# Quantised FFN weights transposed by DMA from the SP queue instead of by TensorE through PSUM bank 6

A Trainium2 kernel in raw Bass, reviewed for correctness before it was run.

## The reference

~~~python
import numpy as np
import jax
import jax.numpy as jnp
def _softmax(x, axis=-1):
    return jax.nn.softmax(x, axis=axis)
def _gelu(x):
    return jax.nn.gelu(x, approximate=True)
def _silu(x):
    return jax.nn.silu(x)
def _sigmoid(x):
    return jax.nn.sigmoid(x)
def _layernorm(x, axis=-1, eps=1e-05):
    m = jnp.mean(x, axis=axis, keepdims=True)
    v = jnp.var(x, axis=axis, keepdims=True)
    return (x - m) / jnp.sqrt(v + eps)
def _scatter_add(tgt, idx, src, axis=0):
    return tgt.at[idx].add(src)
def _segment_sum(src, seg, n):
    return jax.ops.segment_sum(src, seg, n)
kernel_name = 'mk_prb_d1_jaxref_r4_5f0852'
def setup_inputs(seed: int=0):
    np.random.seed(seed)
    _w = jnp.asarray
    def _L0_attn_setup():
        import jax, jax.numpy as jnp
        import numpy as np
        HIDDEN = 1024
        NUM_HEADS = 32
        HEAD_DIM = HIDDEN // NUM_HEADS
        THRESH = 0.001
        key = jax.random.key(seed)
        ks = jax.random.split(key, 9)
        w_std = 0.02
        x = jax.random.normal(ks[0], (4, 1024, HIDDEN), dtype=jnp.float32)
        Wq = jax.random.normal(ks[1], (HIDDEN, HIDDEN), dtype=jnp.float32) * w_std
        bq = jax.random.normal(ks[2], (HIDDEN,), dtype=jnp.float32) * w_std
        Wk = jax.random.normal(ks[3], (HIDDEN, HIDDEN), dtype=jnp.float32) * w_std
        bk = jax.random.normal(ks[4], (HIDDEN,), dtype=jnp.float32) * w_std
        Wv = jax.random.normal(ks[5], (HIDDEN, HIDDEN), dtype=jnp.float32) * w_std
        bv = jax.random.normal(ks[6], (HIDDEN,), dtype=jnp.float32) * w_std
        Wo = jax.random.normal(ks[7], (HIDDEN, HIDDEN), dtype=jnp.float32) * w_std
        bo = jax.random.normal(ks[8], (HIDDEN,), dtype=jnp.float32) * w_std
        return {'x': x, 'Wq': Wq, 'bq': bq, 'Wk': Wk, 'bk': bk, 'Wv': Wv, 'bv': bv, 'Wo': Wo, 'bo': bo}
    _L0_attn_in = _L0_attn_setup()
    def _L0_ffn_setup():
        import jax, jax.numpy as jnp
        import numpy as np
        H = 1024
        I = 3584
        G = 128
        def dequant(q, s, g=G):
            O, In = q.shape
            return (q.reshape(O, In // g, g).astype(s.dtype) * s[:, :, None]).reshape(O, In)
        key = jax.random.key(seed)
        ks = jax.random.split(key, 7)
        x = jax.random.normal(ks[0], (2, 512, H), dtype=jnp.float32)
        def mk_qlinear(kq, ksc, out_d, in_d):
            q = jax.random.randint(kq, (out_d, in_d), -8, 8, dtype=jnp.int32)
            s = jax.random.uniform(ksc, (out_d, in_d // G), dtype=jnp.float32, minval=0.005, maxval=0.02)
            return (q, s)
        gate_q, gate_s = mk_qlinear(ks[1], ks[2], I, H)
        up_q, up_s = mk_qlinear(ks[3], ks[4], I, H)
        down_q, down_s = mk_qlinear(ks[5], ks[6], H, I)
        return {'x': x, 'gate_q': gate_q, 'gate_s': gate_s, 'up_q': up_q, 'up_s': up_s, 'down_q': down_q, 'down_s': down_s}
    _L0_ffn_in = _L0_ffn_setup()
    _d = {'L0_attn_x': _L0_attn_in['x'], 'L0_attn_Wq': _L0_attn_in['Wq'], 'L0_attn_bq': _L0_attn_in['bq'], 'L0_attn_Wk': _L0_attn_in['Wk'], 'L0_attn_bk': _L0_attn_in['bk'], 'L0_attn_Wv': _L0_attn_in['Wv'], 'L0_attn_bv': _L0_attn_in['bv'], 'L0_attn_Wo': _L0_attn_in['Wo'], 'L0_attn_bo': _L0_attn_in['bo'], 'L0_ffn_gate_q': _L0_ffn_in['gate_q'], 'L0_ffn_gate_s': _L0_ffn_in['gate_s'], 'L0_ffn_up_q': _L0_ffn_in['up_q'], 'L0_ffn_up_s': _L0_ffn_in['up_s'], 'L0_ffn_down_q': _L0_ffn_in['down_q'], 'L0_ffn_down_s': _L0_ffn_in['down_s']}
    _x0 = _d['L0_attn_x']
    _d['L0_attn_x'] = jax.random.normal(jax.random.fold_in(jax.random.key(seed), 1), (4, 512, 1024), dtype=_x0.dtype)
    del _x0
    return _d
def reference(L0_attn_x, L0_attn_Wq, L0_attn_bq, L0_attn_Wk, L0_attn_bk, L0_attn_Wv, L0_attn_bv, L0_attn_Wo, L0_attn_bo, L0_ffn_gate_q, L0_ffn_gate_s, L0_ffn_up_q, L0_ffn_up_s, L0_ffn_down_q, L0_ffn_down_s):
    def _L0_attn_ref(x, Wq, bq, Wk, bk, Wv, bv, Wo, bo):
        import jax, jax.numpy as jnp
        import numpy as np
        HIDDEN = 1024
        NUM_HEADS = 32
        HEAD_DIM = HIDDEN // NUM_HEADS
        THRESH = 0.001
        B, S, Hd = x.shape
        H, D = (NUM_HEADS, HEAD_DIM)
        q = (x @ Wq.T + bq).reshape(B, S, H, D)
        k = (x @ Wk.T + bk).reshape(B, S, H, D)
        v = (x @ Wv.T + bv).reshape(B, S, H, D)
        inv_sqrt_d = np.float32(1.0 / np.sqrt(D))
        scores = jnp.einsum('bshd,bsgd->bshg', q, k) * inv_sqrt_d
        scores = jnp.where(scores > THRESH, scores, -jnp.inf)
        attn = jax.nn.softmax(scores, axis=-1)
        out = jnp.einsum('bshg,bsgd->bshd', attn, v).reshape(B, S, Hd)
        return out @ Wo.T + bo
    def _L0_ffn_ref(x, gate_q, gate_s, up_q, up_s, down_q, down_s):
        import jax, jax.numpy as jnp
        import numpy as np
        H = 1024
        I = 3584
        G = 128
        def dequant(q, s, g=G):
            O, In = q.shape
            return (q.reshape(O, In // g, g).astype(s.dtype) * s[:, :, None]).reshape(O, In)
        Wg = dequant(gate_q, gate_s)
        Wu = dequant(up_q, up_s)
        Wd = dequant(down_q, down_s)
        gate_score = jax.nn.silu(jnp.einsum('bsh,ih->bsi', x, Wg))
        intermediate = gate_score * jnp.einsum('bsh,ih->bsi', x, Wu)
        return jnp.einsum('bsi,hi->bsh', intermediate, Wd)
    x = L0_attn_x
    xn = _layernorm(x, axis=-1)
    x = x + _L0_attn_ref(xn, L0_attn_Wq, L0_attn_bq, L0_attn_Wk, L0_attn_bk, L0_attn_Wv, L0_attn_bv, L0_attn_Wo, L0_attn_bo) + _L0_ffn_ref(xn, L0_ffn_gate_q, L0_ffn_gate_s, L0_ffn_up_q, L0_ffn_up_s, L0_ffn_down_q, L0_ffn_down_s)
    return x
_drawn_inputs = setup_inputs
def setup_inputs(seed=0):
    import zlib
    import numpy as np
    out = dict(_drawn_inputs(seed))
    spreads = {}
    factors = {'L0_attn_Wq': 6.413,
     'L0_attn_bq': 8.0,
     'L0_attn_Wk': 6.279,
     'L0_attn_bk': 8.0,
     'L0_attn_Wv': 4.759,
     'L0_attn_bv': 8.0,
     'L0_attn_Wo': 4.758,
     'L0_attn_bo': 38.11}
    for name, (base, spread) in spreads.items():
        noise = np.random.default_rng([zlib.crc32(name.encode()), seed]).standard_normal(out[name].shape)
        drawn = base * np.exp(spread * noise) if base else spread * noise
        out[name] = jnp.asarray(drawn.astype(out[name].dtype))
    for name, factor in factors.items():
        out[name] = (out[name] * factor).astype(out[name].dtype)
    return out
~~~

## The kernel before

This version passed the check below.

Parts that the change does not touch are left out, as marked.

~~~python
from contextlib import ExitStack
import numpy as np
import concourse.bass as bass
from concourse import mybir
F32 = mybir.dt.float32
F16 = mybir.dt.float16
I32 = mybir.dt.int32
ALU = mybir.AluOpType
ACT = mybir.ActivationFunctionType
AX_X = mybir.AxisListType.X
P = 128
HI, LO = 0, 1
BANK = 512
def build(nc, x_in, Wq, bq, Wk, bk, Wv, bv, Wo, bo, gate_q, gate_s, up_q, up_s, down_q, down_s, out):
    B, S, H = x_in.shape
    T = B * S
    KT = H // P
    DH = 32
    NH = H // DH
    TG = P // DH
    GROUPS = P // TG
    INTER = gate_q.shape[0]
    NI = INTER // P
    TT = T // P
    HALF = T // 2
    CHUNK = T // 4
    CT = CHUNK // P
    EPS = 1e-5
    THRESH = 0.001
    INV_SQRT_D = float(np.float32(1.0 / np.sqrt(DH)))
    W_SCALE = 64.0
    W_UNSCALE = 1.0 / W_SCALE
# ... lines 33 to 35 left out
    ctx_dram = nc.dram_tensor("ctx_scratch", [TT, P, 2, KT, P], F16).ap()
    xt_dram = nc.dram_tensor("xt_scratch", [TT, P, 2, KT, P], F16).ap()
    with ExitStack() as whole:
        def sem(name):
            return whole.enter_context(nc.semaphore(name))
        def sb(stack, name, shape, dt):
            return stack.enter_context(nc.sbuf_tensor(name, shape, dt))
# ... lines 43 to 45 left out
        psum = whole.enter_context(nc.psum_tensor("banks", [P, 8, BANK], F32))
# ... lines 47 to 66 left out
        LOWER = 74 * 1024
# ... lines 68 to 129 left out
        pv_done = sem("pv_done")
        pv_out = [sem("pv_out_act"), sem("pv_out_dve")]
        ctx_hi = sem("ctx_hi")
        ctx_lo = sem("ctx_lo")
        ctx_stored = sem("ctx_stored")
        scales_loaded = sem("scales_loaded")
        xt_loaded = sem("xt_loaded")
        wo_loaded = [sem(f"wo_loaded{k}") for k in range(2)]
        wo_turned = sem("wo_turned")
        wo_hi = sem("wo_hi")
        wo_lo = sem("wo_lo")
        ctx_loaded = [sem(f"ctx_loaded{k}") for k in range(2)]
        proj_done = sem("proj_done")
        proj_out = sem("proj_out")
        q_loaded = [sem(f"q_loaded{k}") for k in range(3)]
        q_conv = [sem(f"q_conv{k}") for k in range(3)]
        q_turned = [sem(f"q_turned{k}") for k in range(3)]
        q_ready = [sem(f"q_ready{k}") for k in range(3)]
        gu_done = sem("gu_done")
        gu_first = sem("gu_first")
        gu_added = sem("gu_added")
        silu_done = sem("silu_done")
        h_done = sem("h_done")
        h_hi = sem("h_hi")
        h_lo = sem("h_lo")
        down_done = sem("down_done")
        down_copied = sem("down_copied")
        down_added = sem("down_added")
        tail_done = sem("tail_done")
        tail_added = sem("tail_added")
        res_loaded = [sem(f"res_loaded{k}") for k in range(4)]
        y_stored = sem("y_stored")
        anchors = sem("anchors")
        def anchor(eng):
            eng.sem_inc(anchors, 1)
        block = whole.enter_context(nc.Block())
        GATE, UP, DOWN = 0, 1, 2
        Q, K, V = 0, 1, 2
        STEPS = [["T0"], ["T1"], ["T2"], ["T3"], ["T4"], ["T5"], ["T6", "T7"], ["S0"], ["S1"], ["S2"],
                 ["S3"], ["T8"], ["T9"], ["T10"], ["T11"], ["X"], [], [], [], ["T12"], ["T13", "V0"],
                 ["T14", "V1"], ["T15", "V2"], ["V3"]]
        QUARTERS = len(STEPS)
        STATS_AT, ROOT_AT, NORM_AT, SHIFT_AT, EXP_AT, MASK_AT, DIVIDE_AT, P_AT = 6, 8, 9, 10, 11, 12, 13, 15
        CONTEXT_AT = 2
        LAST_UNITS = (QUARTERS - 2) // 2
        def walk(eng, first, body):
            first()
            body(1)
            with eng.Fori(2, TT - 1) as i:
                body(i)
            body(TT - 1)
            body(TT)
        NEXT_NORM = 18
        def opening(weights, first_x, quarter, next_norm, next_x):
# ... lines 184 to 194 left out
        def steps_of(i, s):
            for name in STEPS[s]:
                kind, n = name[0], int(name[1:] or 0)
                if kind == "X":
                    if not isinstance(i, int) or i + 1 < TT:
                        yield kind, n
                else:
# ... lines 202 to 214 left out
        BATCH_BANK = 2
        def pair(n):
            return psum[:, 4 + 2 * n:6 + 2 * n, :].rearrange("p b c -> p (b c)")
        X_TURN = 4
# ... lines 219 to 250 left out
        def batch_dest(eng, j, m):
# ... lines 252 to 255 left out
            if m >= 12:
                return probs_t[:, (m - 12) * 8 * P:(m - 11) * 8 * P]
            return turned[:, m // 4, :].rearrange("p (t x) -> p t x", x=NH)[:, :, 8 * (m % 4):8 * (m % 4) + 8]
        def batch_source(m):
            return batch_bank(m) if m >= 12 else batch_bank(m).rearrange("p (x t) -> p t x", t=P)
        FIRST_DOWN = 20
        EARLY = 16 - FIRST_DOWN // 2
        def downs(t, idx):
            if idx % 2:
                return
            if idx >= FIRST_DOWN and has_prev(t):
                yield 1, (idx - FIRST_DOWN) // 2
            if idx < FIRST_DOWN and not (isinstance(t, int) and t < 2):
                yield 2, EARLY + idx // 2
        def downs_before(t, idx):
            if idx > FIRST_DOWN:
                return 16 * (t - 1) + (idx - FIRST_DOWN + 1) // 2
            if isinstance(t, int) and t < 2:
                return 0
            return 16 * (t - 2) + (EARLY + (idx + 1) // 2)
        def adds_to(idx):
            return idx - 2 * (1 + idx // 16)
        def has_prev(t):
            return not (isinstance(t, int) and t == 0)
        def has_next(t):
            return not (isinstance(t, int) and t == NI - 1)
        OUT = -1
        LEAD = 11
        TAIL = [(NI - 2, d) for d in range(EARLY, 16)] + [(NI - 1, d) for d in range(LEAD)]
        for d in range(LEAD, 16):
            TAIL += [(OUT, d - LEAD), (NI - 1, d)]
        TAIL += [(OUT, u) for u in range(16 - LEAD, TT)]
        def by_pool(item):
            return item[1] % 3 == (1 if item[0] == OUT else 0)
        TAIL_FROM = 16 * (NI - 2) + EARLY
        TAIL_POOL = [item for item in TAIL if by_pool(item)]
        TAIL_FAST = [item for item in TAIL if not by_pool(item)]
        def made_by(items, half):
            return 1 + max(n for n, (t, d) in enumerate(items) if t == NI - 1 and d // 8 == half)
        TURN_UP, TURN_DOWN, TURN_GATE = 5, 11, 25
        AFTER_TURN = {(TURN_UP + 1) // 2 + EARLY, (TURN_DOWN + 1) // 2 + EARLY, (TURN_GATE + 1 - FIRST_DOWN) // 2}
        def halves_of(d):
            return (1, 0) if d in AFTER_TURN else (0, 1)
        CONV_DOWN, CONV_GATE, CONV_UP = 7, 21, 27
        LAST_USE = (30, 31, 29)
        def gu_pair(n):
            return psum[:, 2 * n:2 * n + 2, :].rearrange("p b c -> p (b c)")
        def turned_weights(mat, t):
            if mat == DOWN:
                return down_t[:, :, :, :].rearrange("p a k o -> p (a k o)")[:, bass.ds((t % 2) * KT * P, KT * P)]
            return gu_t[:, mat, :, :].rearrange("p k o -> p (k o)")
        h_flat = h_parts.rearrange("p a b c d -> p (a b c d)")
        def h_part(t, half, part):
            return h_flat[:, bass.ds((t % 2) * (4 * HALF) + (half * 2 + part) * HALF, HALF)]
        def tiles(eng, body):
            body(0)
            body(1)
            with eng.Fori(2, NI - 1) as t:
                body(t)
            body(NI - 1)
        @block.tensor
        def _(pe):
            mm, turn = nc.tensor.matmul, nc.tensor.transpose
            pe.wait_ge(const_ready, 2)
            def weights(w):
# ... lines 321 to 328 left out
                for k in range(KT):
                    last = turn(weight_pair(w)[:, k * P:(k + 1) * P], w_rows[:, w % 4, k * P:(k + 1) * P],
                                ident32[:])
                last.then_inc(w_turned, 1)
            def turn_x(i):
                pe.wait_ge(xn_ready, i + 1)
                if isinstance(i, int) and i == 0:
                    pe.wait_ge(w_hi, X_TURN - 2)
                    pe.wait_ge(w_lo, X_TURN - 2)
                elif isinstance(i, int) and i == 1:
                    pe.wait_ge(w_hi, 3 * KT - 2)
                    pe.wait_ge(w_lo, 3 * KT - 2)
                else:
                    pe.wait_ge(s_out, (i - 2) * 4 + 3)
                for k in range(KT):
                    last = turn(x_pair(i)[:, k * P:(k + 1) * P], x_tile[:, k * P:(k + 1) * P], ident32[:])
                last.then_inc(x_turned, 1)
            def project(i, s):
# ... lines 347 to 371 left out
            def scores(j, k):
                if k == 0:
                    pe.wait_ge(batch_out[0], j * 8 + 4)
                    pe.wait_ge(batch_out[1], j * 8 + 4)
                    wait_pos(pe, pv_out[0], j * 4)
                    wait_pos(pe, pv_out[1], j * 4)
                elif k >= 2:
                    pe.wait_ge(s_out, j * 4 + (k - 1))
# ... lines 380 to 384 left out
            def head_products(j, k):
# ... lines 386 to 389 left out
                elif k == 1:
# ... lines 391 to 393 left out
                    else:
                        pe.wait_ge(x_lo, min(j + 3, TT))
                        pe.wait_ge(x_hi, min(j + 3, TT))
                else:
                    pe.wait_ge(pv_out[0], j * 4 + (k - 1))
                    pe.wait_ge(pv_out[1], j * 4 + (k - 1))
                pe.wait_ge(batch_out[k % 2], j * 8 + (6 + k // 2 + 1))
                for n in range(8):
# ... lines 402 to 409 left out
            def turn_wo(n2):
                n, half = n2 // 2, n2 % 2
                pe.wait_ge(wo_loaded[n % 2], 16 * (n // 2 + 1))
                if n2 == 0:
                    pe.wait_ge(unit_copied, TT * 6)
                else:
                    pe.wait_ge(wo_hi, n2)
                    pe.wait_ge(wo_lo, n2)
                for k in range(4):
                    last = turn(psum[:, 1, k * P:(k + 1) * P],
                                wo_rows[:, n % 2, (4 * half + k) * P:(4 * half + k + 1) * P], ident32[:])
                last.then_inc(wo_turned, 1)
            def output_unit(n, ks):
# ... lines 423 to 431 left out
                for k in ks:
                    for m, (wp, cp) in enumerate(((HI, HI), (HI, LO), (LO, HI))):
                        last = mm(psum[:, output_bank(n), :], wo_t[:, wp, k, ho * P:(ho + 1) * P],
                                  ctx_t[c % 2][:, :, cp, k, :], start=(k == 0 and m == 0),
                                  stop=(k == KT - 1 and m == 2))
                if ks[-1] == KT - 1:
                    last.then_inc(proj_done, 1)
            def tile_2(i):
                for s in range(QUARTERS):
# ... lines 441 to 443 left out
                        if s < 2 * KT:
                            turn_wo(s)
                        if s >= 2:
                            output_unit(s // 2 - 1, range(4 * (s % 2), 4 * (s % 2) + 4))
                    for kind, n in steps_of(i, s):
                        if kind == "X":
                            turn_x(i + 1)
                        elif kind == "T":
                            batch(i - 1, n)
                        elif kind == "S":
                            scores(i - 1, n)
                        else:
                            head_products(i - 1, n)
            walk(pe, lambda: opening(weights, lambda: turn_x(0), first_quarter, lambda: None,
                             lambda: turn_x(1)), tile_2)
            def turn_q(mat, t, downs_made):
                pe.wait_ge(q_conv[mat], t + 1)
                wait_pos(pe, down_copied, 2 * downs_made - 1)
                bank = psum[:, 6, :].bitcast(F16)
                for k in range(KT):
                    last = turn(bank[:, k * P:(k + 1) * P], q_16[:, mat, k * P:(k + 1) * P], ident16[:])
                last.then_inc(q_turned[mat], 1)
            for n in range(LAST_UNITS, 4 * KT):
                if n == 4 * KT - 1:
                    pe.wait_ge(pv_out[0], TT * 4)
                    pe.wait_ge(pv_out[1], TT * 4)
                    turn_q(GATE, 0, 0)
                    pe.wait_ge(q_ready[GATE], 1)
                    turn_q(UP, 0, 0)
                output_unit(n, range(KT))
            def gate_up(t, idx):
                mat, g, half = idx // 16, idx // 2 % 8, idx % 2
                if idx in (0, 16):
                    pe.wait_ge(q_ready[mat], t + 1)
                if idx >= 3 or has_prev(t):
                    tile_of, before = (t, idx - 3) if idx >= 3 else (t - 1, LAST_USE[idx])
                    if before // 2 % 8:
                        pe.wait_ge(gu_added, tile_of * 28 + (adds_to(before) + 1))
                    else:
                        pe.wait_ge(gu_first, tile_of * 4 + (2 * (before // 16) + before % 2 + 1))
                for c in range(2):
                    for part in (HI, LO):
                        last = mm(psum[:, 2 * (idx % 3) + c, :], gu_t[:, mat, g, :],
                                  xt[:, (2 * half + c) * CT:(2 * half + c + 1) * CT, part, g, :],
                                  start=(part == HI), stop=(part == LO))
                last.then_inc(gu_done, 1)
            def down_operands(t, d):
                if d == 0:
                    pe.wait_ge(q_ready[DOWN], t + 1)
                if d % 8 == 0:
                    pe.wait_ge(h_lo, t * 2 + (d // 8 + 1))
            def down_half(bank, t, d, c):
                half, ho = d // 8, d % 8
                weights = down_t[:, :, :, :].rearrange("p a k o -> p (a k o)")
                for part in (HI, LO):
                    at = (t % 2) * (4 * HALF) + ((half * 2 + part) * HALF + c * BANK)
                    last = mm(psum[:, bank, :], weights[:, bass.ds((t % 2) * (KT * P) + ho * P, P)],
                              h_flat[:, bass.ds(at, BANK)], start=(part == HI), stop=(part == LO))
                return last
            def down(t, d, n, order, order_before, turned=None):
                down_operands(t, d)
                for c in order:
                    wait_pos(pe, down_copied, 2 * n + (order_before.index(c) - 1))
                    if c == 0 and turned:
                        pe.wait_ge(q_ready[turned[0]], turned[1])
                    down_half(6 + c, t, d, c).then_inc(down_done, 1)
            pe.wait_ge(proj_out, 4 * KT)
            pe.wait_ge(xt_loaded, 4 * 16)
            def tile(t):
                for idx in range(32):
                    gate_up(t, idx)
                    for back, d in downs(t, idx):
                        turned = {TURN_UP + 1: (UP, t + 1), TURN_DOWN + 1: (DOWN, t)}.get(idx)
                        if idx == TURN_GATE + 1 and has_next(t):
                            turned = (GATE, t + 2)
                        down(t - back, d, 16 * (t - back) + d, halves_of(d), halves_of((d - 1) % 16), turned)
                    if idx == TURN_UP and has_prev(t):
                        turn_q(UP, t, downs_before(t, idx))
                    if idx == TURN_DOWN and has_prev(t):
                        if isinstance(t, int) and t == 1:
                            pe.wait_ge(q_ready[UP], t + 1)
                        turn_q(DOWN, t - 1, downs_before(t, idx))
                    if idx == TURN_GATE and has_next(t):
                        turn_q(GATE, t + 1, downs_before(t, idx))
            tiles(pe, tile)
            turn_q(DOWN, NI - 1, TAIL_FROM)
            pe.wait_ge(q_ready[DOWN], NI)
            fast = slow = 0
            def turn_out(u, pair_at, done, halves):
                for k in range(KT):
                    last = turn(psum[:, pair_at + k // 4, (k % 4) * P:(k % 4 + 1) * P],
                                acc[:, u // 8, k, (u % 8) * P:(u % 8 + 1) * P], ident32[:])
                    if k == KT - 1 or (halves and k == KT // 2 - 1):
                        last.then_inc(done, 1)
            for t, d in TAIL:
                pool_n = TAIL_FROM + slow
                if t == OUT and d % 8 == 0:
                    pe.wait_ge(down_added, 2 + TAIL_FROM + made_by(TAIL_POOL, d // 8))
                    pe.wait_ge(tail_added, made_by(TAIL_FAST, d // 8))
                if by_pool((t, d)):
                    if t == OUT:
                        pe.wait_ge(down_copied, 2 * pool_n)
                        turn_out(d, 6, down_done, True)
                    else:
                        down(t, d, pool_n, (0, 1), (0, 1))
                    slow += 1
                else:
                    if fast < 3:
                        pe.wait_ge(gu_added, (NI - 1) * 28 + adds_to(LAST_USE[fast]) + 1)
                    else:
                        pe.wait_ge(tail_added, fast - 2)
# ... lines 555 to 562 left out
        def _(act):
            run = nc.scalar.activation
            def weights(w):
                act.wait_ge(w_turned, w + 1)
                run(wt[:, w // KT, HI, :, (w % KT) * P:(w % KT + 1) * P],
                    weight_pair(w).rearrange("p (k r) -> p k r", r=P), ACT.Copy,
                    scale=W_SCALE).then_inc(w_hi, 1)
            def root(i):
                act.wait_ge(ln_var, i + 1)
                run(ln_small[:, 3:4], ln_small[:, 2:3], ACT.Sqrt).then_inc(ln_std, 1)
            def x_part(i):
                act.wait_ge(x_turned, i + 1)
                wait_pos(act, xt_stored, i * 16 - 16)
                wait_pos(act, unit_done, i * 6 - 6)
                flat = xt_tile[:, :, :].rearrange("p a b -> p (a b)")
                run(flat[:, bass.ds((i % 2) * (2 * KT * P), KT * P)], x_pair(i), ACT.Copy).then_inc(x_hi, 1)
            def unit_part(i, u):
                act.wait_ge(unit_copied, i * 6 + (u + 1))
                if not isinstance(i, int) or i:
                    act.wait_ge(batch_done, i * 16 + (4 * (u // 2) - 12))
                dst, src = stack_view(u, HI), unit_view(u)
# ... lines 584 to 586 left out
            def batch_copy(j, m):
                act.wait_ge(batch_done, j * 16 + (m + 1))
                dst = batch_dest(act, j, m)
                run(dst, batch_source(m), ACT.Copy).then_inc(batch_out[0], 1)
            def scores_out(j, k):
                act.wait_ge(s_done, j * 4 + (k + 1))
# ... lines 593 to 599 left out
            def exponentials(j):
                act.wait_ge(shifted, j + 1)
                run(p_c[:], p_c[:], ACT.Exp).then_inc(exp_done, 1)
            def prob_hi(j, q):
                if q == 0:
# ... lines 605 to 609 left out
            def context_hi(j):
                act.wait_ge(pv_out[0], j * 4 + 4)
                act.wait_ge(pv_out[1], j * 4 + 4)
                wait_pos(act, ctx_stored, j * 16)
                run(ctx_parts[:, HI, :, :], ctx_32[:], ACT.Copy).then_inc(ctx_hi, 1)
            def head_copies(j, k):
                act.wait_ge(pv_done, j * 4 + (k + 1))
                if k == 0:
                    wait_pos(act, ctx_lo, j)
                block_copies(j, k, (0, 1), lambda d, s: run(d, s, ACT.Copy), pv_out[0])
            def wo_part(n2):
                act.wait_ge(wo_turned, n2 + 1)
                if n2 == 0:
                    act.wait_ge(unit_done, 6 * TT)
                run(wo_half(HI, n2), wo_bank(), ACT.Copy, scale=W_SCALE).then_inc(wo_hi, 1)
            def output_out(n):
                c, ho = n // KT, n % KT
                act.wait_ge(proj_done, n + 1)
                run(acc[:, c // 2, ho, (c % 2) * CHUNK:(c % 2 + 1) * CHUNK], psum[:, output_bank(n), :], ACT.Identity,
                    bias=bias_o[:, ho:ho + 1], scale=W_UNSCALE).then_inc(proj_out, 1)
            def tile_2(i):
                for s in range(QUARTERS):
                    if s == CONTEXT_AT and not (isinstance(i, int) and i == 1):
                        context_hi(i - 2)
                    if not projects(i):
                        if s < 2 * KT:
                            wo_part(s)
                        if s > 2 and s % 2:
                            output_out(s // 2 - 1)
                    for kind, n in steps_of(i, s):
# ... lines 640 to 645 left out
                        elif kind == "V":
                            head_copies(i - 1, n)
                    if s == ROOT_AT and (not isinstance(i, int) or i + 1 < TT):
                        root(i + 1)
                    if s == EXP_AT:
# ... lines 651 to 653 left out
                            prob_hi(i - 1, q)
                    if s % 4 == 3 and projects(i):
                        unit_part(i, s // 4)
                if not projects(i):
                    context_hi(i - 1)
            root(0)
            def first_quarter(s):
                if s % 4 == 0 and s:
                    unit_part(0, s // 4 - 1)
                if s == QUARTERS - 1:
                    unit_part(0, 5)
            walk(act, lambda: opening(weights, lambda: x_part(0), first_quarter, lambda: root(1),
                              lambda: x_part(1)), tile_2)
            def conv(mat, t):
                act.wait_ge(q_loaded[mat], t * 16 + 16)
                wait_pos(act, q_turned[mat], t)
                run(q_16[:, mat, :], q_raw[:, mat, :], ACT.Copy).then_inc(q_conv[mat], 1)
            def keep(mat, t):
                act.wait_ge(q_turned[mat], t + 1)
                if mat == GATE:
                    wait_pos(act, gu_done, t * 32 - 16)
                if mat == UP:
                    wait_pos(act, gu_done, t * 32)
                if mat == DOWN:
                    wait_pos(act, down_done, t * 32 - 32)
                run(turned_weights(mat, t), psum[:, 6, :].bitcast(F16), ACT.Copy)\
                    .then_inc(q_ready[mat], 1)
            act.wait_ge(xt_stored, 16 * TT)
            act.wait_ge(ctx_lo, TT)
            for n in range(LAST_UNITS, 4 * KT):
                if n == 4 * KT - 4:
                    conv(GATE, 0)
                    conv(UP, 0)
                if n == 4 * KT - 1:
                    keep(GATE, 0)
                    keep(UP, 0)
                output_out(n)
            act.wait_ge(scales_loaded, 3 * 16)
            def first_group(t, mat, half):
                acc_of, scale = (g_acc, gate_scale) if mat == GATE else (u_acc, up_scale)
                act.wait_ge(gu_done, t * 32 + (16 * mat + half + 1))
                if mat == UP:
                    wait_pos(act, h_done, t * 2 + (half - 1))
                else:
                    wait_pos(act, silu_done, t * 2 + (half - 1))
                anchor(act)
                run(acc_of[:, half, :], gu_pair((16 * mat + half) % 3), ACT.Copy,
                    scale=scale[:, :, :].rearrange("p t k -> p (t k)")[:, bass.ds(t * KT, 1)]).then_inc(gu_first, 1)
            def silu(t, half):
                act.wait_ge(gu_added, t * 28 + (12 + half + 1))
                wait_pos(act, h_lo, t * 2 + (half - 1))
                wait_pos(act, h_hi, t * 2 + (half - 1))
                run(h_sb[:, half, :], g_acc[:, half, :], ACT.Silu).then_inc(silu_done, 1)
            def hidden_hi(t, half):
                act.wait_ge(h_done, t * 2 + (half + 1))
                run(h_part(t, half, HI), h_sb[:, half, :], ACT.Copy).then_inc(h_hi, 1)
            def down_copy(t, d, n, order):
                scale = 1.0
                if not (isinstance(t, int) and t == OUT):
                    scale = down_scale[:, :, :].rearrange("p h t -> p (h t)")[:, bass.ds(t + (d % 8) * NI, 1)]
                act.wait_ge(down_added, n + 1)
                buffer = (n if isinstance(n, int) else d) % 2
                for m, c in enumerate(order):
                    act.wait_ge(down_done, 2 * n + (m + 1))
                    anchor(act)
                    run(down_tmp[:, buffer, c * BANK:(c + 1) * BANK], psum[:, 6 + c, :], ACT.Copy, scale=scale)\
                        .then_inc(down_copied, 1)
            def tile(t):
                for idx in range(32):
                    if idx in (0, 1, 16, 17):
                        first_group(t, idx // 16, idx % 2)
                    for back, d in downs(t, idx):
                        down_copy(t - back, d, 16 * (t - back) + d, halves_of(d))
                    if idx == TURN_UP and has_prev(t):
                        keep(UP, t)
                    if idx == CONV_DOWN and has_prev(t):
                        conv(DOWN, t - 1)
                    if idx == TURN_DOWN and has_prev(t):
                        keep(DOWN, t - 1)
                    if idx in (9, 13) and has_prev(t):
                        hidden_hi(t - 1, (idx - 9) // 4)
                    if idx in (19, 23):
                        silu(t, (idx - 19) // 4)
                    if idx == CONV_GATE and has_next(t):
                        conv(GATE, t + 1)
                    if idx == TURN_GATE and has_next(t):
                        keep(GATE, t + 1)
                    if idx == CONV_UP and has_next(t):
                        conv(UP, t + 1)
            tiles(act, tile)
            conv(DOWN, NI - 1)
            keep(DOWN, NI - 1)
            hidden_hi(NI - 1, 0)
            hidden_hi(NI - 1, 1)
            for n, (t, d) in enumerate(TAIL_POOL):
                down_copy(t, d, TAIL_FROM + n, (0, 1))
        @block.vector
        def _(dve):
            v = nc.vector
            def layer_stats(i):
                dve.wait_ge(x_loaded, i * 16 + 16)
                for c in range(2):
                    v.bn_stats(stats[:, c, :], x_tile[:, c * 512:(c + 1) * 512]).then_inc(ln_stats, 1)
                dve.wait_ge(ln_stats, i * 2 + 2)
                anchor(dve)
                v.bn_aggr(ln_small[:, 0:2], stats[:, :, :]).then_inc(ln_mv, 1)
                dve.wait_ge(ln_mv, i + 1)
                v.tensor_scalar(ln_small[:, 2:3], ln_small[:, 1:2], EPS, None, ALU.add).then_inc(ln_var, 1)
            def layer_norm(i):
                dve.wait_ge(ln_std, i + 1)
# ... lines 764 to 779 left out
            def unit_copy(i, u):
                dve.wait_ge(unit_done, i * 6 + (u + 1))
                wait_pos(dve, unit_lo, i * 6 + (u - 1))
                v.scalar_tensor_tensor(out=unit32[:, u % 2, :], in0=psum[:, u % 2, :], scalar=W_UNSCALE,
                                       in1=bias_qkv[:, u // 2, (u % 2) * BANK:(u % 2 + 1) * BANK],
                                       op0=ALU.mult, op1=ALU.add).then_inc(unit_copied, 1)
# ... lines 786 to 856 left out
            def add_group(t, idx):
                mat, g, half = idx // 16, idx // 2 % 8, idx % 2
                acc_of, scale = (g_acc, gate_scale) if mat == GATE else (u_acc, up_scale)
                before = 14 * mat + 2 * (g - 1) + half
                dve.wait_ge(gu_done, t * 32 + (idx + 1))
                if g == 1:
                    dve.wait_ge(gu_first, t * 4 + (2 * mat + half + 1))
# ... lines 864 to 873 left out
            def hidden_lo(t, half):
                dve.wait_ge(h_hi, t * 2 + (half + 1))
                v.tensor_tensor(h_part(t, half, LO), h_sb[:, half, :], h_part(t, half, HI), ALU.subtract)\
                    .then_inc(h_lo, 1)
            def tile(t):
                if has_prev(t):
                    hidden(t - 1, 0)
# ... lines 881 to 888 left out
            hidden(NI - 1, 1)
            dve.wait_ge(down_added, 2 + TAIL_FROM)
            for n, (t, d) in enumerate(TAIL_FAST):
                if n in (0, 2):
# ... lines 893 to 905 left out
        def _(pool):
            g = nc.gpsimd
            g.memset(ident32[:], 0.0).then_inc(const_mem, 1)
            g.memset(ident16[:], 0.0).then_inc(const_mem, 1)
            pool.wait_ge(const_mem, 2)
            for m in (ident32, ident16):
# ... lines 912 to 943 left out
            def add_down(at, half, ho):
                pool.wait_ge(down_copied, at * 2 + 2)
                pool.wait_ge(down_added, at + 1)
                buffer = (at if isinstance(at, int) else 8 * half + ho) % 2
# ... lines 948 to 954 left out
            for n, (t, d) in enumerate(TAIL_POOL):
                at = TAIL_FROM + n
                if t == OUT:
                    pool.wait_ge(down_copied, at * 2 + 2)
                    pool.wait_ge(res_loaded[d // 4], 16)
                    g.tensor_tensor(x_res[:, d, :], x_res[:, d, :], down_tmp[:, at % 2, :], ALU.add)\
# ... lines 961 to 964 left out
        def _(sp):
# ... lines 966 to 992 left out
            def store_context(j):
                sp.wait_ge(ctx_lo, j + 1)
                anchor(sp)
                sp.dma_start(ctx_dram.rearrange("t p a k c -> t p (a k c)")[bass.ds(j, 1), :, :]
                             .rearrange("t p c -> (t p) c"),
# ... lines 998 to 1006 left out
            def tile_2(i):
                if not isinstance(i, int) or i + 1 < TT:
                    load_x(i + 1)
                    store_xt(i + 1)
                if not projects(i):
                    for n in range(2, KT):
                        load_wo(n)
                    sp.wait_ge(unit_done, 6 * TT)
                    load_context(1)
                if isinstance(i, int) and i == TT - 1:
                    sp.wait_ge(unit_done, 6 * (TT - 1) + 2)
                    load_wo(0)
                    load_wo(1)
# ... lines 1020 to 1022 left out
            walk(sp, lambda: store_xt(1), tile_2)
            sp.wait_ge(ctx_stored, 16 * TT)
            sp.wait_ge(xt_stored, 16 * TT)
            sp.wait_ge(pv_done, 4 * TT)
            for dst, s_in in ((gate_scale, gate_s), (up_scale, up_s)):
                sp.dma_start(dst[:], s_in.rearrange("(t p) g -> p t g", p=P)).then_inc(scales_loaded, 16)
# ... lines 1029 to 1032 left out
                    load_context(c + 2)
                sp.dma_start(xt[:, c * CT:(c + 1) * CT, :, :, :].rearrange("p t a k c -> p t (a k c)"),
                             xt_dram[c * CT:(c + 1) * CT].rearrange("t p a k c -> p t (a k c)"))\
                    .then_inc(xt_loaded, 16)
            sp.wait_ge(proj_done, 3 * KT)
            def load_q(mat, t):
                wait_pos(sp, q_conv[mat], t)
                anchor(sp)
                if mat == DOWN:
                    sp.dma_start(q_raw[:, DOWN, :].rearrange("p (h i) -> p h i", i=P),
                                 down_q[:, bass.ds(t * P, P)].rearrange("(h p) i -> p h i", p=P))\
                        .then_inc(q_loaded[mat], 16)
                else:
                    src = gate_q if mat == GATE else up_q
                    sp.dma_start(q_raw[:, mat, :], src[bass.ds(t * P, P), :]).then_inc(q_loaded[mat], 16)
            for mat in (GATE, UP, DOWN):
                load_q(mat, 0)
            with sp.Fori(1, NI) as t:
                for mat in (GATE, UP, DOWN):
                    load_q(mat, t)
            sp.wait_ge(gu_done, NI * 32)
            for c in range(4):
                sp.dma_start(x_res[:, 4 * c:4 * c + 4, :],
                             x_rows[4 * c * P:4 * (c + 1) * P, :].rearrange("(t p) h -> p t h", p=P))\
                    .then_inc(res_loaded[c], 16)
            for u in range(TT):
                if by_pool((OUT, u)):
                    sp.wait_ge(down_added, 2 + TAIL_FROM + TAIL_POOL.index((OUT, u)) + 1)
                else:
                    sp.wait_ge(tail_added, TAIL_FAST.index((OUT, u)) + 1)
                sp.dma_start(out_rows[u * P:(u + 1) * P, :], x_res[:, u, :]).then_inc(y_stored, 16)
            sp.wait_ge(y_stored, 16 * TT)
_INS = ["L0_attn_x", "L0_attn_Wq", "L0_attn_bq", "L0_attn_Wk", "L0_attn_bk", "L0_attn_Wv", "L0_attn_bv",
        "L0_attn_Wo", "L0_attn_bo", "L0_ffn_gate_q", "L0_ffn_gate_s", "L0_ffn_up_q", "L0_ffn_up_s",
        "L0_ffn_down_q", "L0_ffn_down_s"]
_OUTS = [((4, 512, 1024), "float32")]
def kernel(**inputs):
    import numpy as _np
    import concourse.bacc as _bacc
    from concourse import mybir as _mybir
    from concourse.bass_utils import run_bass_kernel_spmd as _run
    nc = _bacc.Bacc("TRN2", target_bir_lowering=False, num_devices=1)
    arrays, args = {}, []
    for name in _INS:
        a = _np.ascontiguousarray(inputs[name])
        arrays[f"in_{name}_dram"] = a
        args.append(nc.dram_tensor(f"in_{name}_dram", a.shape, _mybir.dt.from_np(a.dtype), kind="ExternalInput").ap())
    for i, (shape, dtype) in enumerate(_OUTS):
        dt = _mybir.dt.from_np(_np.dtype(dtype))
        args.append(nc.dram_tensor(f"out_{i}_dram", shape, dt, kind="ExternalOutput").ap())
# ... lines 1083 to 1087 left out
~~~

## The change

Each tile of gate, up and down weights is loaded as int32, converted to fp16 by ScalarE, and now transposed from `q_16` straight into `gu_t` or `down_t` with `sp.dma_start_transpose`. This removes eight TensorE transposes and one ScalarE evacuation per weight tile, and inside TensorE's `tile(t)` PSUM bank 6 is left to the down products alone. `q_ready` now counts 16 per transpose and also tells ScalarE that `q_16` may be overwritten. The SP program becomes a software pipeline that interleaves loads for tile t+1 with the transposes.

~~~diff
--- before.py
+++ after.py
@@ -142,9 +142,8 @@
         proj_done = sem("proj_done")
         proj_out = sem("proj_out")
         q_loaded = [sem(f"q_loaded{k}") for k in range(3)]
         q_conv = [sem(f"q_conv{k}") for k in range(3)]
-        q_turned = [sem(f"q_turned{k}") for k in range(3)]
         q_ready = [sem(f"q_ready{k}") for k in range(3)]
         gu_done = sem("gu_done")
         gu_first = sem("gu_first")
         gu_added = sem("gu_added")
@@ -291,12 +290,10 @@
         TAIL_POOL = [item for item in TAIL if by_pool(item)]
         TAIL_FAST = [item for item in TAIL if not by_pool(item)]
         def made_by(items, half):
             return 1 + max(n for n, (t, d) in enumerate(items) if t == NI - 1 and d // 8 == half)
-        TURN_UP, TURN_DOWN, TURN_GATE = 5, 11, 25
-        AFTER_TURN = {(TURN_UP + 1) // 2 + EARLY, (TURN_DOWN + 1) // 2 + EARLY, (TURN_GATE + 1 - FIRST_DOWN) // 2}
         def halves_of(d):
-            return (1, 0) if d in AFTER_TURN else (0, 1)
+            return (0, 1)
         CONV_DOWN, CONV_GATE, CONV_UP = 7, 21, 27
         LAST_USE = (30, 31, 29)
         def gu_pair(n):
             return psum[:, 2 * n:2 * n + 2, :].rearrange("p b c -> p (b c)")
@@ -455,27 +452,14 @@
                         else:
                             head_products(i - 1, n)
             walk(pe, lambda: opening(weights, lambda: turn_x(0), first_quarter, lambda: None,
                              lambda: turn_x(1)), tile_2)
-            def turn_q(mat, t, downs_made):
-                pe.wait_ge(q_conv[mat], t + 1)
-                wait_pos(pe, down_copied, 2 * downs_made - 1)
-                bank = psum[:, 6, :].bitcast(F16)
-                for k in range(KT):
-                    last = turn(bank[:, k * P:(k + 1) * P], q_16[:, mat, k * P:(k + 1) * P], ident16[:])
-                last.then_inc(q_turned[mat], 1)
             for n in range(LAST_UNITS, 4 * KT):
-                if n == 4 * KT - 1:
-                    pe.wait_ge(pv_out[0], TT * 4)
-                    pe.wait_ge(pv_out[1], TT * 4)
-                    turn_q(GATE, 0, 0)
-                    pe.wait_ge(q_ready[GATE], 1)
-                    turn_q(UP, 0, 0)
                 output_unit(n, range(KT))
             def gate_up(t, idx):
                 mat, g, half = idx // 16, idx // 2 % 8, idx % 2
                 if idx in (0, 16):
-                    pe.wait_ge(q_ready[mat], t + 1)
+                    pe.wait_ge(q_ready[mat], 16 * t + 16)
                 if idx >= 3 or has_prev(t):
                     tile_of, before = (t, idx - 3) if idx >= 3 else (t - 1, LAST_USE[idx])
                     if before // 2 % 8:
                         pe.wait_ge(gu_added, tile_of * 28 + (adds_to(before) + 1))
@@ -488,9 +472,9 @@
                                   start=(part == HI), stop=(part == LO))
                 last.then_inc(gu_done, 1)
             def down_operands(t, d):
                 if d == 0:
-                    pe.wait_ge(q_ready[DOWN], t + 1)
+                    pe.wait_ge(q_ready[DOWN], 16 * t + 16)
                 if d % 8 == 0:
                     pe.wait_ge(h_lo, t * 2 + (d // 8 + 1))
             def down_half(bank, t, d, c):
                 half, ho = d // 8, d % 8
@@ -499,36 +483,24 @@
                     at = (t % 2) * (4 * HALF) + ((half * 2 + part) * HALF + c * BANK)
                     last = mm(psum[:, bank, :], weights[:, bass.ds((t % 2) * (KT * P) + ho * P, P)],
                               h_flat[:, bass.ds(at, BANK)], start=(part == HI), stop=(part == LO))
                 return last
-            def down(t, d, n, order, order_before, turned=None):
+            def down(t, d, n, order, order_before):
                 down_operands(t, d)
                 for c in order:
                     wait_pos(pe, down_copied, 2 * n + (order_before.index(c) - 1))
-                    if c == 0 and turned:
-                        pe.wait_ge(q_ready[turned[0]], turned[1])
                     down_half(6 + c, t, d, c).then_inc(down_done, 1)
             pe.wait_ge(proj_out, 4 * KT)
+            pe.wait_ge(pv_out[0], TT * 4)
+            pe.wait_ge(pv_out[1], TT * 4)
             pe.wait_ge(xt_loaded, 4 * 16)
             def tile(t):
                 for idx in range(32):
                     gate_up(t, idx)
                     for back, d in downs(t, idx):
-                        turned = {TURN_UP + 1: (UP, t + 1), TURN_DOWN + 1: (DOWN, t)}.get(idx)
-                        if idx == TURN_GATE + 1 and has_next(t):
-                            turned = (GATE, t + 2)
-                        down(t - back, d, 16 * (t - back) + d, halves_of(d), halves_of((d - 1) % 16), turned)
-                    if idx == TURN_UP and has_prev(t):
-                        turn_q(UP, t, downs_before(t, idx))
-                    if idx == TURN_DOWN and has_prev(t):
-                        if isinstance(t, int) and t == 1:
-                            pe.wait_ge(q_ready[UP], t + 1)
-                        turn_q(DOWN, t - 1, downs_before(t, idx))
-                    if idx == TURN_GATE and has_next(t):
-                        turn_q(GATE, t + 1, downs_before(t, idx))
+                        down(t - back, d, 16 * (t - back) + d, halves_of(d), halves_of((d - 1) % 16))
             tiles(pe, tile)
-            turn_q(DOWN, NI - 1, TAIL_FROM)
-            pe.wait_ge(q_ready[DOWN], NI)
+            pe.wait_ge(q_ready[DOWN], 16 * NI)
             fast = slow = 0
             def turn_out(u, pair_at, done, halves):
                 for k in range(KT):
                     last = turn(psum[:, pair_at + k // 4, (k % 4) * P:(k % 4 + 1) * P],
@@ -665,29 +637,16 @@
             walk(act, lambda: opening(weights, lambda: x_part(0), first_quarter, lambda: root(1),
                               lambda: x_part(1)), tile_2)
             def conv(mat, t):
                 act.wait_ge(q_loaded[mat], t * 16 + 16)
-                wait_pos(act, q_turned[mat], t)
+                wait_pos(act, q_ready[mat], 16 * t)
                 run(q_16[:, mat, :], q_raw[:, mat, :], ACT.Copy).then_inc(q_conv[mat], 1)
-            def keep(mat, t):
-                act.wait_ge(q_turned[mat], t + 1)
-                if mat == GATE:
-                    wait_pos(act, gu_done, t * 32 - 16)
-                if mat == UP:
-                    wait_pos(act, gu_done, t * 32)
-                if mat == DOWN:
-                    wait_pos(act, down_done, t * 32 - 32)
-                run(turned_weights(mat, t), psum[:, 6, :].bitcast(F16), ACT.Copy)\
-                    .then_inc(q_ready[mat], 1)
             act.wait_ge(xt_stored, 16 * TT)
             act.wait_ge(ctx_lo, TT)
             for n in range(LAST_UNITS, 4 * KT):
                 if n == 4 * KT - 4:
                     conv(GATE, 0)
                     conv(UP, 0)
-                if n == 4 * KT - 1:
-                    keep(GATE, 0)
-                    keep(UP, 0)
                 output_out(n)
             act.wait_ge(scales_loaded, 3 * 16)
             def first_group(t, mat, half):
                 acc_of, scale = (g_acc, gate_scale) if mat == GATE else (u_acc, up_scale)
@@ -723,27 +682,20 @@
                     if idx in (0, 1, 16, 17):
                         first_group(t, idx // 16, idx % 2)
                     for back, d in downs(t, idx):
                         down_copy(t - back, d, 16 * (t - back) + d, halves_of(d))
-                    if idx == TURN_UP and has_prev(t):
-                        keep(UP, t)
                     if idx == CONV_DOWN and has_prev(t):
                         conv(DOWN, t - 1)
-                    if idx == TURN_DOWN and has_prev(t):
-                        keep(DOWN, t - 1)
                     if idx in (9, 13) and has_prev(t):
                         hidden_hi(t - 1, (idx - 9) // 4)
                     if idx in (19, 23):
                         silu(t, (idx - 19) // 4)
                     if idx == CONV_GATE and has_next(t):
                         conv(GATE, t + 1)
-                    if idx == TURN_GATE and has_next(t):
-                        keep(GATE, t + 1)
                     if idx == CONV_UP and has_next(t):
                         conv(UP, t + 1)
             tiles(act, tile)
             conv(DOWN, NI - 1)
-            keep(DOWN, NI - 1)
             hidden_hi(NI - 1, 0)
             hidden_hi(NI - 1, 1)
             for n, (t, d) in enumerate(TAIL_POOL):
                 down_copy(t, d, TAIL_FROM + n, (0, 1))
@@ -1044,13 +996,35 @@
                         .then_inc(q_loaded[mat], 16)
                 else:
                     src = gate_q if mat == GATE else up_q
                     sp.dma_start(q_raw[:, mat, :], src[bass.ds(t * P, P), :]).then_inc(q_loaded[mat], 16)
+            def turn_q(mat, t):
+                sp.wait_ge(q_conv[mat], t + 1)
+                if mat == GATE and has_prev(t):
+                    sp.wait_ge(gu_done, t * 32 - 16)
+                if mat == UP and has_prev(t):
+                    sp.wait_ge(gu_done, t * 32)
+                if mat == DOWN and not (isinstance(t, int) and t < 2):
+                    sp.wait_ge(down_done, t * 32 - 32)
+                anchor(sp)
+                sp.dma_start_transpose(turned_weights(mat, t).rearrange("p (k o) -> p k o", o=P),
+                                       q_16[:, mat, :]).then_inc(q_ready[mat], 16)
             for mat in (GATE, UP, DOWN):
                 load_q(mat, 0)
-            with sp.Fori(1, NI) as t:
-                for mat in (GATE, UP, DOWN):
-                    load_q(mat, t)
+            turn_q(GATE, 0)
+            turn_q(UP, 0)
+            def tile(t):
+                load_q(GATE, t + 1)
+                load_q(UP, t + 1)
+                turn_q(DOWN, t)
+                load_q(DOWN, t + 1)
+                turn_q(GATE, t + 1)
+                turn_q(UP, t + 1)
+            tile(0)
+            tile(1)
+            with sp.Fori(2, NI - 1) as t:
+                tile(t)
+            turn_q(DOWN, NI - 1)
             sp.wait_ge(gu_done, NI * 32)
             for c in range(4):
                 sp.dma_start(x_res[:, 4 * c:4 * c + 4, :],
                              x_rows[4 * c * P:4 * (c + 1) * P, :].rearrange("(t p) h -> p t h", p=P))\
~~~

## The check

The check is the build for the chip, then a run in the instruction-level simulator with its race detector on. The run must end, and the outputs must be finite and agree with the reference within bounds. The ways it can end:

A. it passes
B. a data race: two accesses to the same memory (SBUF, PSUM or DRAM) that nothing orders, a PSUM bank conflict among them
C. a semaphore race: a wait that different increments can meet, or an increment or clear that is not ordered with a wait and can change what the wait sees
D. deadlock or hang: instructions wait on each other for ever, whether the build finds the cycle, the simulator stops, or the run times out
E. NaN or inf turns up in an output or on the way
F. wrong values: finite, but they differ from the reference by more than the check allows
G. a read of memory that was never written or still holds another tile's data, or an access out of bounds
H. the build refuses the kernel: no space, an operand or instruction that the hardware rules do not allow, or a check of the builder such as low-precision accumulation
I. the chip stops the program with an error

## The review, before the run

**SP program order against ScalarE and TensorE (least trusted).** Each engine runs in program order, so a wait on SP now holds back every later transpose. The SP body is:

`load_q(GATE, t + 1)`, `load_q(UP, t + 1)`, `turn_q(DOWN, t)`, `load_q(DOWN, t + 1)`, `turn_q(GATE, t + 1)`, `turn_q(UP, t + 1)`.

Trace `tile(0)` on SP:
- `load_q(GATE, 1)` and `load_q(UP, 1)` need `q_conv` ≥ 1. ScalarE supplies this at `n == 4 * KT - 4`.
- `turn_q(DOWN, 0)` begins with `sp.wait_ge(q_conv[mat], t + 1)`, that is `q_conv[DOWN]` ≥ 1.

The only source of that increment is ScalarE's `if idx == CONV_DOWN and has_prev(t): conv(DOWN, t - 1)`. `CONV_DOWN` is 7, so `conv(DOWN, 0)` runs in ScalarE's tile 1 at idx 7. The prologue converts only GATE and UP.

ScalarE reaches idx 7 of tile 1 only after `first_group(1, GATE, 0)` at idx 0. That call does `act.wait_ge(gu_done, t * 32 + (16 * mat + half + 1))`, which is `gu_done` ≥ 33.

The 33rd increment is TensorE's `gate_up(1, 0)`. It first does `pe.wait_ge(q_ready[mat], 16 * t + 16)`, which is `q_ready[GATE]` ≥ 32.

The second 16 for `q_ready[GATE]` comes from `turn_q(GATE, 1)`, which stands behind `turn_q(DOWN, 0)` on SP. The cycle is closed:
- SP waits for `q_conv[DOWN]` = 1 and has 0.
- ScalarE waits for `gu_done` = 33 and has 32.
- TensorE waits for `q_ready[GATE]` = 32 and has 16.

No other engine increments these semaphores. In the old version the SP loop held only loads. The gate turn for t+1 was done by TensorE at `TURN_GATE` of tile t, independent of tile t's down conversion, so no such cycle existed.

**Tile 0 up to that point.** `turn_q(GATE, 0)` and `turn_q(UP, 0)` wait only on `q_conv` ≥ 1. `gate_up(0, ·)` waits for 16 on the right semaphore. `conv(GATE, 1)` needs `q_loaded` ≥ 32 and `q_ready` ≥ 16, and both arrive. Tile 0 gate/up therefore finishes and the stall comes at tile 1.

**`q_16` reuse.** `wait_pos(act, q_ready[mat], 16 * t)` holds the conversion until the previous transpose has fully landed. One transpose per semaphore is in flight, so 16 is unambiguous.

**`gu_t` and `down_t` reuse.** GATE waits for `gu_done` ≥ 32t−16, UP for 32t, and DOWN for `down_done` ≥ 32t−32. These match the old `keep` guards. Safe.

**First write of `gu_t`.** It may now start while output units 4·KT−4 onward still run. The old `keep(UP, 0)` could already overlap the last unit, so aliasing with `wo_t` or the context tile is unlikely, but the layout lines are not shown. Attention-phase users are covered because ScalarE passed `ctx_lo` ≥ TT before converting.

**PSUM banks 6 and 7.** With `halves_of` always (0, 1), `down` waits for `down_copied` 2n−1 and then 2n, and `down_copy` uses the same order. The `pv_out` waits now stand before the FFN loop. Safe.

**Transpose legality.** The data is fp16, 128 partitions, destination in SBUF, issued from an HWDGE queue. The Trainium skill's page on DMA allows that. All transposes are on one stream, so the corruption it describes between two streams does not arise. The [128, 1024] to [128, 8, 128] form and the register offset for `down_t` inside the loop are the remaining build risk.

**Numerics.** Integers from −8 to 7 are exact in fp16. If the transpose blocks land as `p k o`, the layout equals the old one.

**Loop counts.** GATE and UP turn for tiles 0 to NI−1, and DOWN turns NI times with the final call. `16 * NI` matches.

Chances: A 3%, B 3%, C 2%, D 80%, E 1%, F 2%, G 1%, H 7%, I 1%.

Forecast: D.

## The result

The version deadlocked.

~~~text
DeadlockException: Deadlock detected!
simulate(): machine quiescent with 5 timeline(s) still parked — deadlock:
  core 0 I-3191: parked on SemWait { wait: SyncWait { sync_type: semaphore, id: 162, ant_name: Some("q_ready0"), wait_mode: sem_ge_imm, wait_value: Some(32), wait_reg: None }, receive_overhead_ns: 12 }
  core 0 I-5335: parked on SemWait { wait: SyncWait { sync_type: semaphore, id: 165, ant_name: Some("gu_done"), wait_mode: sem_ge_imm, wait_value: Some(33), wait_reg: None }, receive_overhead_ns: 4 }
  core 0 I-6764: parked on SemWait { wait: SyncWait { sync_type: semaphore, id: 165, ant_name: Some("gu_done"), wait_mode: sem_ge_imm, wait_value: Some(35), wait_reg: None }, receive_overhead_ns: 11 }
  core 0 I-7532: parked on SemWait { wait: SyncWait { sync_type: semaphore, id: 173, ant_name: Some("down_copied"), wait_mode: sem_ge_reg, wait_value: None, wait_reg: Some("Pool_tmp_7528") }, receive_overhead_ns: 8 }
  core 0 I-7904: parked on SemWait { wait: SyncWait { sync_type: semaphore, id: 161, ant_name: Some("q_conv2"), wait_mode: sem_ge_imm, wait_value: Some(1), wait_reg: None }, receive_overhead_ns: 0 }
  Core 0: ACT waits for PE, PE waits for SP, SP waits for ACT.
  The program has branches, so an instruction said to be still to come may never run.
  Core 0: ACT is stuck at I-5335 (EventSemaphore, just before kernel.py:659): gu_done (Sem165) is 32 and must be >= 33. PE I-3195 (Matmult, kernel.py:470) would add 1, but comes 4 instructions after I-3191, where PE is stuck; 95 more instructions would add to it.
  Core 0: PE is stuck at I-3191 (EventSemaphore, just before kernel.py:470): q_ready0 (Sem162) is 16 and must be >= 32. SP I-7912 (DmaTransposeAnt, kernel.py:1009) would add 16, but comes 5 instructions after I-7904, where SP is stuck; 2 more instructions would add to it.
  Core 0: SP is stuck at I-7904 (EventSemaphore, just before kernel.py:1009): q_conv2 (Sem161) is 0 and must be >= 1. ACT I-5342 (Activation, kernel.py:642) would add 1, but comes 4 instructions after I-5335, where ACT is stuck; 3 more instructions would add to it.
  Core 0: PL is stuck at I-7532 (RegisterAlu, just before kernel.py:900): down_copied (Sem173) is 0 and must be >= 2. ACT I-5362 (Activation, kernel.py:678) would add 1, but comes 14 instructions after I-5335, where ACT is stuck; 105 more instructions would add to it.
[cut]
~~~

## The repair

A later version passed the same check. Against the failing version:

~~~diff
--- before.py
+++ after.py
@@ -1009,26 +1009,29 @@
                 sp.dma_start_transpose(turned_weights(mat, t).rearrange("p (k o) -> p k o", o=P),
                                        q_16[:, mat, :]).then_inc(q_ready[mat], 16)
             for mat in (GATE, UP, DOWN):
                 load_q(mat, 0)
             turn_q(GATE, 0)
             turn_q(UP, 0)
             def tile(t):
                 load_q(GATE, t + 1)
                 load_q(UP, t + 1)
-                turn_q(DOWN, t)
-                load_q(DOWN, t + 1)
+                if has_prev(t):
+                    turn_q(DOWN, t - 1)
+                    load_q(DOWN, t)
                 turn_q(GATE, t + 1)
                 turn_q(UP, t + 1)
             tile(0)
             tile(1)
             with sp.Fori(2, NI - 1) as t:
                 tile(t)
+            turn_q(DOWN, NI - 2)
+            load_q(DOWN, NI - 1)
             turn_q(DOWN, NI - 1)
             sp.wait_ge(gu_done, NI * 32)
             for c in range(4):
                 sp.dma_start(x_res[:, 4 * c:4 * c + 4, :],
                              x_rows[4 * c * P:4 * (c + 1) * P, :].rearrange("(t p) h -> p t h", p=P))\
                     .then_inc(res_loaded[c], 16)
             for u in range(TT):
                 if by_pool((OUT, u)):
                     sp.wait_ge(down_added, 2 + TAIL_FROM + TAIL_POOL.index((OUT, u)) + 1)
~~~

## Which parts matter

Each of these was run through the same check:

- only the part of the repair at lines 1018 to 1019 (from `turn_q(DOWN, t)`) of the failing version: deadlocked, as before
- only the part of the repair at lines 1026 to 1026 (from `turn_q(DOWN, NI - 1)`) of the failing version: deadlocked, as before

## Why

**The fault.** The fault is the order of SP's program in the new `tile(t)`:

`turn_q(DOWN, t)` / `load_q(DOWN, t + 1)` / `turn_q(GATE, t + 1)` / `turn_q(UP, t + 1)`

It asks for the down weights of tile t one tile earlier than ScalarE converts them. On ScalarE the conversion is `if idx == CONV_DOWN and has_prev(t):` / `conv(DOWN, t - 1)`, with `CONV_DOWN` = 7. So `conv(DOWN, 0)` stands in ScalarE's tile 1.

**Code order on each engine:**
- SP, trip `tile(0)`: `turn_q(DOWN, 0)` stands before `turn_q(GATE, 1)`.
- ScalarE, tile 1: `first_group(1, GATE, 0)` at idx 0 stands before `conv(DOWN, 0)` at idx 7.
- TensorE, tile 1: the wait on `q_ready[GATE]` stands before the matmuls of `gate_up(1, 0)`.

**Who waits for whom:**
- SP waits at `sp.wait_ge(q_conv[mat], t + 1)` for `q_conv2` ≥ 1. It is 0, because ScalarE has not reached idx 7.
- ScalarE waits for `gu_done` ≥ 1·32 + 16·0 + 0 + 1 = 33. It is 32, which is all of tile 0.
- TensorE waits for `q_ready0` ≥ 16·1 + 16 = 32. It is 16, from `turn_q(GATE, 0)`. The other 16 come from `turn_q(GATE, 1)`, behind SP's wait.

These are the three values the tool prints, with "ACT waits for PE, PE waits for SP, SP waits for ACT". The Pool wait (`down_copied` ≥ 2, which is `at` = 0 in `at * 2 + 2`) only follows from the cycle. So does the wait for `gu_done` ≥ 35, which fits VectorE's `add_group(1, 2)`: 32 + 2 + 1.

The counts were right: DOWN was loaded and turned NI times. Only the order was wrong.

**The repair.** Under `if has_prev(t):`, lines 1018 to 1019 become `turn_q(DOWN, t - 1)` and `load_q(DOWN, t)`. `tile(0)` then goes straight to `turn_q(GATE, 1)`. In tile t, SP now waits for conversions in ScalarE's own order: DOWN t−1 at idx 7, GATE t+1 at idx 21, UP t+1 at idx 27. The cycle is gone, and no wait value was loosened, so this is a cure.

The shift leaves the loop one tile short. Its last trip, t = NI−2, turns DOWN NI−3 and loads DOWN NI−2. The lines added after the loop, `turn_q(DOWN, NI - 2)` and `load_q(DOWN, NI - 1)`, supply the rest.

**What the partial runs decide.** Each part alone deadlocked, so both are needed.
- With only the lines after the loop, `tile(0)` is unchanged and the first cycle stands.
- With only the shift, the code predicts a stop in the last tile (NI = 28). SP goes from the loop to `turn_q(DOWN, 27)` and waits for `q_conv2` ≥ 28. TensorE, at idx 20, calls `down(NI - 2, 0)` and waits for `q_ready2` ≥ 16·26 + 16 = 432 with 416 supplied. ScalarE then stops at the matching `down_copy`, so it never reaches `conv(DOWN, NI - 1)`.

No part of the printed repair is idle.

**Not settled.** The runs of parts do not show where they parked, so the place in the second case is read from the code. The tool's report is cut after the Pool line. No run shows whether the DMA transposes are faster than the old TensorE path.

## On a chip

The chip would hang too: each engine has its own in-order program, and nothing outside the cycle raises `q_conv2`, `gu_done` or `q_ready0`. This rests on the code and on the Trainium skill's page on debugging hangs, which lists an unsatisfiable set of semaphore waits as a cause of kernel hangs; no chip run is shown.

## The review in hindsight

The review was right. The step that decided it was to look up where the increment for SP's new wait is issued, instead of only whether it exists: "`CONV_DOWN` is 7, so `conv(DOWN, 0)` runs in ScalarE's tile 1 at idx 7." From there it followed what ScalarE must pass before idx 7, and what TensorE must pass before that, until it came back to SP. Its three needed values (1, 33, 32) and three actual values (0, 32, 16) are the tool's.

It also noted that the loop counts agreed, and did not take that as proof of progress. The count of DOWN transposes was indeed correct in the failing version.

The places it left open were the form accepted by `dma_start_transpose`, the order in which the transpose blocks land, the register offset into `down_t`, and the possible overlap of `gu_t` with `wo_t` or the context tile. The repaired version keeps that code and passed the same check, so none of them was a fault the check catches.

## What to carry to other kernels

When work moves to another engine's queue, it joins that queue's program order: for each new wait, find the trip and position at which the increment is issued, and list what that engine must pass first. Matching totals of increments and waits say nothing about this; the failing version's totals were right. Compare the order in which the consumer asks with the order in which the producer delivers, most of all in the first trips, where one operand is handled a tile later than the others. If a software pipeline is shifted by one trip, add the work it drops at the end, since here the shift without the added epilogue still deadlocked.
